# A change to a kernel

A Trainium2 kernel in raw Bass. Each change is traced through the code before it is run; then its result is given, and at the end why.

## The inputs

From the reference program:

~~~python
kernel_name = 'mk_recurrent_d2_jaxref_r8_e2d2df'
~~~

The reference program's inputs, by name, type and shape:

~~~text
L0_attn_x: float32 [2, 2048, 128]
L0_attn_Wq: float32 [128, 128]
L0_attn_bq: float32 [128]
L0_attn_Wk: float32 [128, 128]
L0_attn_bk: float32 [128]
L0_attn_Wv: float32 [128, 128]
L0_attn_bv: float32 [128]
L0_attn_Wo: float32 [128, 128]
L0_attn_bo: float32 [128]
L0_attn_rw: float32 [16, 8, 64]
L0_ffn_Wg: float32 [128, 8]
L0_ffn_W1: float32 [8, 128, 256]
L0_ffn_b1: float32 [8, 256]
L0_ffn_W2: float32 [8, 256, 128]
L0_ffn_b2: float32 [8, 128]
L1_attn_rope_cos: float32 [508, 4]
L1_attn_rope_sin: float32 [508, 4]
L1_attn_wq: float32 [128, 128]
L1_attn_wk: float32 [128, 128]
L1_attn_wv: float32 [128, 128]
L1_attn_wo: float32 [128, 128]
L1_attn_q_norm_w: float32 [8]
L1_attn_k_norm_w: float32 [8]
L1_ffn_Wg: float32 [128, 8]
L1_ffn_bg: float32 [8]
L1_ffn_W1: float32 [8, 128, 512]
L1_ffn_W2: float32 [8, 512, 128]
~~~

## The kernel

This version passes the check below. Parts that the changes do not touch are left out, as marked.

~~~python
from contextlib import ExitStack
import concourse.bass as bass
from concourse import mybir
F32 = mybir.dt.float32
BF16 = mybir.dt.bfloat16
ALU = mybir.AluOpType
ACT = mybir.ActivationFunctionType
X_AXIS = mybir.AxisListType.X
P = 128
BATCH, SEQ, D = 2, 2048, 128
TOK = BATCH * SEQ
TILES = TOK // P
CHUNK = 512
CHUNKS = TOK // CHUNK
TPC = CHUNK // P
HEADS = 16
DK = D // HEADS
PAIRS = HEADS // 2
# ... lines 19 to 22 left out
PARTS = 3
GROUPS = 4
GT = TILES // GROUPS
# ... lines 26 to 33 left out
HEAD_ROWS = 64
# ... lines 35 to 38 left out
def bc(ap, shape):
    return ap.to_broadcast(shape)
def stage_semaphores(k, ctx, stage, again=False):
    nc, taken = k.nc, []
    if not again:
        return lambda name: k.whole.enter_context(nc.semaphore(stage + name))
    def clear(failed, *_):
        if failed:
            return
        with nc.Block() as block:
            @block.gpsimd
            def _(pool):
                for semaphore in taken:
                    pool.sem_clear(semaphore)
    def sem(name):
        taken.append(ctx.enter_context(nc.semaphore(stage + name)))
        return taken[-1]
    ctx.push(clear)
    return sem
def constants(k, pool):
    cleared = k.cleared
    for ap, value in k.clear:
        pool.memset(ap, value).then_inc(k.rw_cleared, 1)
    pool.memset(k.ident[:, :], 0.0).then_inc(cleared, 1)
    pool.memset(k.identb[:, :], 0.0).then_inc(cleared, 1)
    pool.memset(k.ones[:, :], 1.0)
    pool.memset(k.before[:, :], 1.0).then_inc(cleared, 1)
    pool.memset(k.zeros[:, :], 0.0).then_inc(k.zeros_ready, 1)
    pool.iota(k.number[:, :], [[1, SLOT_TILES0]], base=0, channel_multiplier=0, allow_small_or_imprecise_dtypes=True)
# ... lines 68 to 74 stand in the diff
    for m in (k.ident, k.identb):
        pool.affine_select(out=m[:, :], in_=m[:, :], compare_op=ALU.not_equal, fill=1.0, base=0,
                           pattern=[[-1, P]], channel_multiplier=1).then_inc(cleared, 1)
    n += 2
    pool.wait_ge(cleared, n)
    pool.memset(k.pair_mask[0:FEAT, 0:DK], 1.0).then_inc(cleared, 1)
    pool.wait_ge(cleared, n + 1)
    pool.memset(k.pair_mask[FEAT:P, DK:2 * DK], 1.0).then_inc(cleared, 1)
# ... lines 83 to 89 stand in the diff
    with ExitStack() as ctx:
        sem = stage_semaphores(k, ctx, f"{tag}_")
        xc = ctx.enter_context(nc.sbuf_tensor(f"{tag}_centred", [P, TILES, D], F32))
        sq = rows if rows is not None else ctx.enter_context(nc.sbuf_tensor(f"{tag}_squares", [P, TILES, D], F32))
        st = ctx.enter_context(nc.sbuf_tensor(f"{tag}_stats", [P, 5, TILES], F32))
        total, mean, var, root, rstd = (st[:, i, :] for i in range(5))
        summed, centred, squared, varred, rooted, scaled, normed, turned, evacuated = (
            sem(n) for n in ("summed", "centred", "squared", "varred", "rooted", "scaled", "normed",
                             "turned", "evacuated"))
        block = ctx.enter_context(nc.Block())
        def tiles(g):
            return slice(g * GT, (g + 1) * GT)
        if load is not None:
            @block.sync
            def _(sp):
                if x_dram is not None:
                    k.load_gate(sp)
                    x_tiles = x_dram.rearrange("b (t p) d -> p (b t) d", p=P)
                    for g in range(GROUPS):
                        sp.dma_start(x[:, tiles(g), :], x_tiles[:, tiles(g), :]).then_inc(k.x_in[g], 16)
                load(sp)
# ... lines 111 to 134 left out
        def _(pool):
            if x_dram is not None:
                constants(k, pool)
            for g in range(GROUPS):
                pool.wait_ge(scaled, g + 1)
                nc.gpsimd.tensor_tensor(sq[:, tiles(g), :], xc[:, tiles(g), :],
                                        bc(rstd[:, tiles(g)].unsqueeze(2), [P, GT, D]), ALU.mult).then_inc(normed, 1)
# ... lines 142 to 160 left out
        def _(pe):
            if x_dram is not None:
                pe.wait_ge(k.cleared, k.identities_cleared)
            for g in range(GROUPS):
                pe.wait_ge(normed, g + 1)
                for c in (2 * g, 2 * g + 1):
                    if c >= 7:
                        pe.wait_ge(evacuated, c - 6)
                    for t in range(TPC):
                        mm = nc.tensor.transpose(bank[:, 1 + c % 7, t * P:(t + 1) * P], sq[:, c * TPC + t, :], k.ident[:, :])
# ... lines 171 to 178 left out
def keys_and_routing(k, w, r0, rows, sorted_dram, qT, num_w, den_w, corrections):
    nc = k.nc
    xnT, bank = k.xnT, k.bank
    with ExitStack() as ctx:
        sem = stage_semaphores(k, ctx, "kr_", again=True)
        sb = lambda name, shape, dt=F32: ctx.enter_context(nc.sbuf_tensor(f"kr_{name}", shape, dt))
        RING = 2
# ... lines 186 to 197 left out
        tiles = sb("tiles", [P, 3, EXPERTS])
        past = sb("past", [P, SLOT_TILES0, EXPERTS])
        at = sb("at", [P, SLOT_TILES0])
        one = sb("one", [P, TILES])
        (cleared, q_ready, k_ready, v_ready, q_out, k_out, v_out, feat_ready, feat_out, kv_done, kv_taken, kvT_ready,
         weights_out, sums_ready, sums_out, stepped, exp_ready, exped, hot_ready, counted, slot_ready) = (
            sem(n) for n in ("cleared", "q_ready", "k_ready", "v_ready", "q_out", "k_out", "v_out", "feat_ready",
                             "feat_out", "kv_done", "kv_taken", "kvT_ready", "weights_out", "sums_ready", "sums_out",
                             "stepped", "exp_ready", "exped", "hot_ready", "counted", "slot_ready"))
        scattered = k.whole.enter_context(nc.semaphore("kr_scattered"))
        block = ctx.enter_context(nc.Block())
        COUNT_BANK, P_BANK, F_BANK, KV_BANK = 0, 1, 3, 7
        U = TILES // 2
        U_BATCH = U // BATCH
# ... lines 212 to 214 left out
        def _(sp):
            k.load_late_weights(sp)
        @block.gpsimd
        def _(pool):
            pool.memset(v[:, :, :, 2 * DK + 1:32], 0.0).then_inc(cleared, 1)
            pool.memset(v[:, :, :, 2 * DK:2 * DK + 1], 1.0).then_inc(cleared, 1)
            pool.memset(eps[:, :], EPS).then_inc(cleared, 1)
            pool.memset(num_w[:, :, :, :], 0.0).then_inc(cleared, 1)
            pool.memset(den_w[:, :, :, :], 0.0).then_inc(cleared, 1)
            pool.wait_ge(k.zeros0_stored, 16 * ZERO_STORES)
            for i in range(2):
                pool.wait_ge(slot_ready, i + 1)
                for t in range(TILES):
                    pool.indirect_dma_start(sorted_dram, bass.IndirectOffsetOnAxis(ap=r0.slot[i][:, t:t + 1], axis=0),
                                            rows[:, t, :], None).then_inc(scattered, 16)
            pool.wait_ge(scattered, 16 * 2 * TILES)
        @block.tensor
        def _(pe):
            k.wait_weights(pe)
            def project(n):
                at = n * CHUNK
                x_in = xnT[:, at:at + CHUNK]
                if n:
                    pe.wait_ge(k_out, n)
                nc.tensor.matmul(bank[:, P_BANK + 3 * n % 2, :], w.Wq[:, :], x_in, start=True, stop=True).then_inc(q_ready, 1)
                if n:
                    pe.wait_ge(v_out, n)
                nc.tensor.matmul(bank[:, P_BANK + (3 * n + 1) % 2, :], w.Wk[:, :], x_in, start=True, stop=True).then_inc(k_ready, 1)
                pe.wait_ge(q_out, n + 1)
                for t in range(TPC):
                    mm = nc.tensor.matmul(bank[:, P_BANK + (3 * n + 2) % 2, t * P:(t + 1) * P], xnT[:, at + t * P:at + (t + 1) * P],
                                          w.Wv[:, :], start=True, stop=True)
                mm.then_inc(v_ready, 1)
# ... lines 248 to 466 left out
def sorted_pairs_of_experts(k, WB, r0, sorted_dram, made_dram):
    nc = k.nc
    bank = k.bank
    R = 3
    HB = HIDDEN0 // P
    FROM = (0, 4, 12, 24, 36, 48, 60, 68, SLOT_TILES0)
    NG = len(FROM) - 1
    NT = SLOT_TILES0 // TPC
    TR = 3
    with ExitStack() as ctx:
        sem = stage_semaphores(k, ctx, "ep_", again=True)
        sb = lambda name, shape, dt=F32: ctx.enter_context(nc.sbuf_tensor(f"ep_{name}", shape, dt))
# ... lines 479 to 485 left out
        block = ctx.enter_context(nc.Block())
        H_BANK, Y_BANK, T_BANK = 0, 3, 6
# ... lines 488 to 491 left out
        def _(sp):
            for g in range(NG):
                sp.dma_start(group(g), dram_tiles(sorted_dram, g)).then_inc(x_in[g], 16)
            for g in range(NG):
                sp.wait_ge(y_out, FROM[g + 1])
                sp.dma_start(dram_tiles(made_dram, g), group(g)).then_inc(made_stored, 16)
            sp.wait_ge(made_stored, 16 * NG)
# ... lines 499 to 579 left out
def queries_and_gate(k, w, r0, made_dram, qT, num_w, den_w, corrections, y):
    nc = k.nc
    bank = k.bank
    with ExitStack() as ctx:
        sem = stage_semaphores(k, ctx, "qg_", again=True)
        sb = lambda name, shape, dt=F32: ctx.enter_context(nc.sbuf_tensor(f"qg_{name}", shape, dt))
        RING = 2
# ... lines 587 to 589 left out
        product = sb("product", [P, 2, CHUNK])
        gathered = [k.whole.enter_context(nc.semaphore(f"qg_gathered{n}")) for n in range(CHUNKS)]
        (feat_ready, feat_out, sums_ready, den_out, inverted, out_ready, s_ready, s_out, scaled, summed, gate_ready, gated, added) = (
            sem(n) for n in ("feat_ready", "feat_out", "sums_ready", "den_out", "inverted", "out_ready", "s_ready", "s_out",
                             "scaled", "summed", "gate_ready", "gated", "added"))
        block = ctx.enter_context(nc.Block())
        F_BANK, N_BANK, D_BANK, S_BANK = 0, 4, 6, 7
        @block.gpsimd
        def _(pool):
            for t in range(TILES):
                for i in range(2):
                    pool.indirect_dma_start(y[i][:, t, :], None, made_dram,
                                            bass.IndirectOffsetOnAxis(ap=r0.slot[i][:, t:t + 1], axis=0)).then_inc(gathered[t // TPC], 16)
# ... lines 603 to 626 left out
            def project(n):
                pe.wait_ge(out_ready, n + 1)
                if n:
                    pe.wait_ge(s_out, n)
                for t in range(TPC):
                    mm = nc.tensor.matmul(bank[:, S_BANK, t * P:(t + 1) * P], outT[:, n % 2, t * P:(t + 1) * P], w.Wo[:, :],
                                          start=True, stop=True)
                mm.then_inc(s_ready, 1)
# ... lines 635 to 665 left out
            def gate(n):
                act.wait_ge(summed, (n + 1) * TPC)
                at = y[0][:, n * TPC:(n + 1) * TPC, :]
                nc.scalar.activation(at, at, ACT.Silu).then_inc(gate_ready, 1)
# ... lines 670 to 723 left out
    to = (k.queries, k.keys)[i][pair % 2]
    b, p = divmod(pair, PAIRS)
    for h in range(2):
        of = slice(2 * DK * p + DK * h, 2 * DK * p + DK * (h + 1))
# ... lines 728 to 733 left out
def route_and_operands(k, w, bg, rows, r, sorted_dram, slots_of, U, V):
    nc = k.nc
    bank, xnT = k.bank, k.xnT
    TG = 2
    COLS = TG * P
    NG = TOK // COLS
    GB = SEQ // COLS
    ROPED = TPC // TG
    R = 2
    QK = 2 * D
    with ExitStack() as ctx:
        sem = stage_semaphores(k, ctx, "ro_")
        sb = lambda name, shape, dt=F32: ctx.enter_context(nc.sbuf_tensor(f"ro_{name}", shape, dt))
# ... lines 747 to 752 left out
        tiles = sb("tiles", [P, 3, EXPERTS])
        past = sb("past", [P, SLOT_TILES, EXPERTS])
        at = sb("at", [P, SLOT_TILES])
        one = sb("one", [P, TILES])
# ... lines 757 to 773 left out
        block = ctx.enter_context(nc.Block())
        wide = [P, TILES, EXPERTS]
        NW = TILES * EXPERTS
        SUM_BANK, COUNT_BANK = 6, 7
        V_BANK, T_BANK = 2, 6
# ... lines 779 to 786 left out
        def _(sp):
            sp.wait_ge(scattered, 16 * TILES)
            for i, (a, b) in enumerate(SLOT_GROUPS):
                sp.dma_start(slots_of(a, b), sorted_dram[a * P:b * P, :].rearrange("(j p) d -> p j d", p=P)).then_inc(k.slots_in[i], 16)
        @block.gpsimd
        def _(pool):
            pool.wait_ge(k.zeros_stored, 16 * 8)
            pool.wait_ge(slot_ready, 1)
            for t in range(TILES):
                pool.indirect_dma_start(sorted_dram, bass.IndirectOffsetOnAxis(ap=r.slot[:, t:t + 1], axis=0),
                                        rows[:, t, :], None).then_inc(scattered, 16)
# ... lines 798 to 800 left out
            def project(g):
                if g >= 2:
                    pe.wait_ge(scaled, g - 1)
                    pe.wait_ge(v_out, g - 1)
                for t in range(TG):
                    at = g * COLS + t * P
                    nc.tensor.matmul(bank[:, first_bank(g) + t, 0:QK], xnT[:, at:at + P], w.wqkv[:, 0:QK], start=True, stop=True)
                    mm = nc.tensor.matmul(bank[:, first_bank(g) + V_BANK, t * P:(t + 1) * P], xnT[:, at:at + P], w.wqkv[:, QK:3 * D],
                                          start=True, stop=True)
                mm.then_inc(projected, 1)
# ... lines 811 to 881 left out
        def _(dve):
# ... lines 883 to 987 left out
            def remainder(g):
# ... lines 989 to 993 left out
                else:
                    for i in range(2):
                        ins = nc.vector.scalar_tensor_tensor(rest[:, g % R, i], turned_bank(g)[:, i], of_row[:, i:i + 1], of_part(g, 0)[:, i],
# ... lines 997 to 1012 left out
def sorted_experts(k, tag, W1, W2, r, made_dram, slots_of, slotsT, U):
    nc = k.nc
    bank = k.bank
    HB = r.hidden // P
    R = 3
    with ExitStack() as ctx:
        sem = stage_semaphores(k, ctx, f"{tag}_")
        sb = lambda name, shape, dt=F32: ctx.enter_context(nc.sbuf_tensor(f"{tag}_{name}", shape, dt))
# ... lines 1021 to 1026 left out
        block = ctx.enter_context(nc.Block())
        H_BANK, Y_BANK, T_BANK = 0, R, 2 * R
        T_BANKS = 8 - T_BANK
# ... lines 1030 to 1035 left out
        def _(sp):
            sp.wait_ge(rows_ready, 4)
            for pair in range(2):
                for i in range(2):
                    load_rows(k, sp, U, pair, i, (k.q_loaded, k.k_loaded)[i][pair])
            for a, b in SLOT_GROUPS:
                sp.wait_ge(y_out, b)
                sp.dma_start(made_dram[a * P:b * P, :].rearrange("(j p) d -> p j d", p=P), slots_of(a, b)).then_inc(k.made_stored, 16)
            sp.wait_ge(k.made_stored, 16 * len(SLOT_GROUPS))
        @block.tensor
        def _(pe):
            def turn(n):
# ... lines 1048 to 1051 left out
                for j in in_turn(n):
                    at = j % TPC * P
                    mm = nc.tensor.transpose(bank[:, T_BANK + n % T_BANKS, at:at + P], slot(j), k.ident[:, :])
                mm.then_inc(x_turned, 1)
            def hidden(j):
# ... lines 1057 to 1062 left out
                for i in range(HB):
                    mm = nc.tensor.matmul(bank[:, H_BANK + u, i * P:(i + 1) * P], w1[:, u, i * P:(i + 1) * P],
                                          slotsT[:, at:at + P], start=True, stop=True)
                mm.then_inc(h_ready, 1)
            def made(j):
# ... lines 1068 to 1072 left out
                for i in range(HB):
                    mm = nc.tensor.matmul(bank[:, Y_BANK + u, 0:D], hT[:, u, i * P:(i + 1) * P], w2[:, u, i * D:(i + 1) * D],
# ... lines 1075 to 1086 left out
        def _(pool):
            for par in range(2):
                pool.memset(k.queries[par][:, :], 0.0).then_inc(rows_cleared, 1)
                pool.memset(k.keys[par][:, :], 0.0).then_inc(rows_cleared, 1)
                pool.memset(k.values[par][:, :, :, DK + 1:32], 0.0).then_inc(rows_cleared, 1)
                pool.memset(k.values[par][:, :, :, DK:DK + 1], 1.0).then_inc(rows_cleared, 1)
            pool.wait_ge(rows_cleared, 8)
            for par in range(2):
                pool.memset(k.keys[par][SHIFT:SHIFT + PARTS, :], 1.0).then_inc(rows_ready, 1)
                pool.memset(k.keys[par][HEAD_ROWS + SHIFT:HEAD_ROWS + SHIFT + PARTS, :], 1.0).then_inc(rows_ready, 1)
        @block.vector
        def _(dve):
            dve.wait_ge(k.experts_in, 32)
            for j in range(SLOT_TILES):
                u = j % R
                at = dve.value_load(r.weight_at[0:1, j:j + 1], min_val=0, max_val=(EXPERTS - 1) * r.hidden)
                if j >= R:
                    dve.wait_ge(y_ready, j - R + 1)
                nc.vector.tensor_copy(w1[:, u, :], W1[:, bass.ds(at, r.hidden)]).then_inc(w1_ready, 1)
                nc.vector.tensor_copy(w2[:, u, :], W2[:, bass.ds(at, HB * D)]).then_inc(w2_ready, 1)
# ... lines 1107 to 1133 left out
def invert_sums(k, dve, pair):
    dve.wait_ge(k.sums_in[pair % 2], 16 * (SEQ // CHUNK) * (pair // 2 + 1))
    if pair >= 2:
        dve.wait_ge(k.inv_stored[pair % 2], 16 * (pair // 2))
    k.nc.vector.reciprocal(k.inverses[:, pair % 2, :], k.sums[:, pair % 2, :]).then_inc(k.inv_ready, 1)
def store_inverses(k, sp, inverses_dram, pair):
    sp.wait_ge(k.inv_ready, pair + 1)
    sp.dma_start(inverses_dram[pair].rearrange("c h (a i) -> (c h a) i", i=32), k.inverses[:, pair % 2, :]).then_inc(k.inv_stored[pair % 2], 16)
def load_inverses(k, sp, inverses_dram, scale_rows, pair):
    b, p = divmod(pair, PAIRS)
# ... lines 1144 to 1150 stand in the diff
    QC = SEQ // CHUNK
    NPAIRS = BATCH * PAIRS
    NCHUNKS = NPAIRS * QC
    S = 2 * NK
    WIDE = 2
    PER_TILE = QC // WIDE
    UNITS = 2 * TPC * PER_TILE
    HALF = CHUNK // 2
    R = 3
    MR = 4 // WIDE
    S_BANK, M_BANK, O_BANK = 0, 3, 7
    PR = 16
    G = 4
    AHEAD = 24
# ... lines 1165 to 1171 stand in the diff
        queries, keys, values = k.queries, k.keys, k.values
        probs = k.shared[:, :].rearrange("p (n t) -> p n t", n=PR)
        tops = sb("tops", [P, 2, 2 * TPC, PER_TILE])
        neg = sb("neg", [P, 2 * TPC])
        left = sb("left", [P, 2, 2 * TPC])
# ... lines 1177 to 1186 stand in the diff
        q_loaded, k_loaded = k.q_loaded, k.k_loaded
        later_keys = [sem(f"later_keys{par}") for par in range(2)]
        block = ctx.enter_context(nc.Block())
        head_of = lambda s: s // 2 % 2
        keys_of = lambda s: s // G * 2 + s % 2
        maximum_of = lambda a: (1 - head_of(a), a // (2 * QC), a // G * 2 % QC + a % 2)
        head_rows = lambda h: slice(h * HEAD_ROWS, (h + 1) * HEAD_ROWS)
# ... lines 1194 to 1199 stand in the diff
                pair, c = divmod(m, QC)
                sp.wait_ge(shift_ready, m + 1)
                if m >= 2:
# ... lines 1203 to 1205 left out
                for i in range(PARTS):
                    sp.dma_start(queries[pair % 2][SHIFT + i:P:HEAD_ROWS, c * CHUNK:(c + 1) * CHUNK].rearrange("h (t p) -> h t p", t=TPC),
                                 shiftT[2 * TPC * i:2 * TPC * (i + 1), m % 2, :]).then_inc(shift_in[m % 2], 16)
            def place_sums(n):
                pair, c = divmod(n, QC)
                b, p = divmod(pair, PAIRS)
                sp.wait_ge(sums_out, n + 1)
                if pair >= 2 and c == 0:
                    sp.wait_ge(inv_ready, pair - 1)
                for j in range(4):
                    q, h = divmod(j, 2)
                    to = 2 * DK * p + DK * h
                    at = b * SEQ + c * CHUNK + q * HALF
                    sp.dma_start(attnT[to:to + DK, at:at + HALF], sumsT[32 * j:32 * j + DK, n % SR, :]).then_inc(attn_in[b][n % 2], 16)
                sp.dma_start(k.sums[32 * c:32 * c + 32, pair % 2, :],
                             sumsT[DK:P:32, n % SR, :].rearrange("j (a i) -> j a i", a=8)).then_inc(sums_in[pair % 2], 16)
            place_shifts(0)
            for n in range(NCHUNKS):
                pair, c = divmod(n, QC)
                if n + 1 < NCHUNKS:
                    place_shifts(n + 1)
# ... lines 1227 to 1242 stand in the diff
            def before_copy():
                pool.sem_inc(copy_allowed, 1)
            def load(pair):
                before_copy()
                for h in range(2):
                    at = pair * 2 * DK + h * DK
                    nc.gpsimd.tensor_copy(values[pair % 2][:, :, h, 0:DK], V[:, :, at:at + DK]).then_inc(v_loaded, 1)
            def parts(m):
# ... lines 1251 to 1253 left out
                of = lambda i: shift[:, 0:2 * PARTS * TPC].rearrange("p (i h t) -> p i h t", h=2, i=PARTS)[:, i]
# ... lines 1255 to 1257 left out
                nc.gpsimd.tensor_copy(of(0), src).then_inc(shift_step, 1)
                pool.wait_ge(shift_step, 4 * m + 1)
                nc.gpsimd.tensor_tensor(rest[0], src, of(0), ALU.subtract).then_inc(shift_step, 1)
                pool.wait_ge(shift_step, 4 * m + 2)
                before_copy()
                nc.gpsimd.tensor_copy(of(1), rest[0]).then_inc(shift_step, 1)
                pool.wait_ge(shift_step, 4 * m + 3)
                nc.gpsimd.tensor_tensor(rest[1], rest[0], of(1), ALU.subtract).then_inc(shift_step, 1)
# ... lines 1266 to 1271 stand in the diff
            for n in range(NCHUNKS):
                pair, c = divmod(n, QC)
                if n + 1 < NCHUNKS:
                    parts(n + 1)
                if c == 0 and pair + 1 < NPAIRS:
                    if pair:
                        pool.wait_ge(p_used, n * S // G)
# ... lines 1279 to 1294 stand in the diff
            def free_bank(n, s):
                if n * S + s >= R:
                    pe.wait_ge(p_ready, n * S + s - R + 1)
            def maximum(m, a):
                pair, c = divmod(m, QC)
# ... lines 1300 to 1307 left out
                if a % WIDE == 0 and u >= MR:
                    pe.wait_ge(m_out, u - MR + 1)
                rows = head_rows(h)
                at = (c * TPC + qt) * P
                mm = nc.tensor.matmul(bank[:, unit_bank(u) + a % WIDE, :], queries[pair % 2][rows, at:at + P],
# ... lines 1313 to 1315 left out
            def score(n, s):
# ... lines 1317 to 1322 left out
                nc.tensor.matmul(bank[:, bank_of(n, s), :], keys[pair % 2][rows, at:at + P],
                                 queries[pair % 2][rows, c * CHUNK:(c + 1) * CHUNK], start=True, stop=True).then_inc(s_ready, 1)
            def weigh(n, g, half):
                pair, c = divmod(n, QC)
                if g == 0 and half == 0:
                    if c == 0:
                        pe.wait_ge(v_loaded, 2 * (pair + 1))
                    if n:
                        pe.wait_ge(sums_out, n)
                pe.wait_ge(p_ready, n * S + G * g + 3 + half)
                kt = 2 * g + half
                for j in range(4):
                    q, h = divmod(j, 2)
                    s = G * g + 2 * h + half
                    mm = nc.tensor.matmul(bank[32 * j:32 * j + 32, O_BANK, 0:HALF], values[pair % 2][:, kt, h, :],
                                          probs[:, s % PR, q * HALF:(q + 1) * HALF], start=(kt == 0), stop=(kt == NK - 1),
# ... lines 1339 to 1344 stand in the diff
                maximum(1, a)
                if a >= AHEAD - FIRST_SCORES:
                    score(0, a - (AHEAD - FIRST_SCORES))
            for n in range(NCHUNKS):
                last = n == NCHUNKS - 1
                ahead = (n + 1) * S + AHEAD
                for s in range(FIRST_SCORES, S if last else S + FIRST_SCORES):
                    score(n + s // S, s % S)
                    if ahead < NCHUNKS * S:
                        maximum(*divmod(ahead, S))
                        ahead += 1
                    g = s // G - 1
                    if s % G == 1 and g:
                        weigh(n, g, 0)
                    if s % G == 3:
# ... lines 1360 to 1367 stand in the diff
                act.wait_ge(s_ready, n * S + s + 1)
                groups = n * (S // G) + s // G + 1 - PR // G
# ... lines 1370 to 1378 stand in the diff
                nc.scalar.activation(sumsT[:, n % SR, :], bank[:, O_BANK, 0:HALF], ACT.Copy).then_inc(sums_out, 1)
            for n in range(NCHUNKS):
                for s in range(S):
# ... lines 1382 to 1387 stand in the diff
            def negate(m):
                if m:
                    dve.wait_ge(shift_ready, m)
                dve.wait_ge(m_out, (m + 1) * UNITS)
                nc.vector.tensor_reduce(neg[:, :], tops[:, m % 2], X_AXIS, ALU.max, negate=True).then_inc(neg_ready, 1)
            for m in range(NCHUNKS):
                for u in range(UNITS):
                    h, qt, kb = maximum_of(u * WIDE)
                    at = unit_bank(m * UNITS + u)
                    dve.wait_ge(m_ready, m * UNITS + u + 1)
                    nc.vector.tensor_reduce(tops[:, m % 2, h * TPC + qt, kb // WIDE:kb // WIDE + 1],
# ... lines 1399 to 1469 stand in the diff
            return ctx.enter_context(nc.sbuf_tensor(name, shape, dt))
        k, w = Core(), Core()
        k.nc = nc
        k.whole = whole
        k.bank = whole.enter_context(nc.psum_tensor("bank", [P, 8, CHUNK], F32))
        k.x = sb(whole, "x", [P, TILES, D])
        k.xnT = sb(whole, "xnT", [P, TOK])
        k.ident = sb(whole, "ident", [P, P])
# ... lines 1478 to 1483 stand in the diff
        w.norm_w = sb(whole, "norm_w", [P, 2, DK])
        w.cos = sb(whole, "cos", [P, TPC, DK // 2])
        w.sin = sb(whole, "sin", [P, TPC, DK // 2])
# ... lines 1487 to 1490 left out
        g_rows = sb(whole, "g_rows", [P, TILES, D])
        k.before = sb(whole, "before", [P, P])
# ... lines 1493 to 1498 left out
        k.stored = whole.enter_context(nc.semaphore("out_stored"))
# ... lines 1500 to 1506 left out
        r.gathered = [whole.enter_context(nc.semaphore(f"gathered{g}")) for g in range(GROUPS)]
        def gather(pool, t):
# ... lines 1509 to 1511 left out
        r.gate = sb(whole, "gate1", [P, TILES])
# ... lines 1513 to 1517 left out
        first = ExitStack()
        w.Wq, w.Wk, w.Wv = (sb(first, n, [P, D]) for n in ("Wq", "Wk", "Wv"))
        w.Wo = sb(first, "Wo", [P, D])
        w.rw = sb(first, "rw", [P, HEADS * FEAT])
# ... lines 1522 to 1531 left out
        r0.gate = [sb(first, f"pair_gate{i}", [P, TILES]) for i in range(2)]
        r0.weight_at = sb(first, "pair_weight_at", [P, SLOT_TILES0], mybir.dt.int32)
        column = lambda v: v.rearrange("(p o) -> p o", o=1)
        spread = lambda v: v.rearrange("(o n) -> o n", o=1).partition_broadcast(P)
# ... lines 1536 to 1542 left out
        late_loads = [(of_expert[:, :, 0:hidden0], a["L0_ffn_W1"].rearrange("e d h -> d e h")),
                      (of_expert[:, :, b1_at:b2_at], a["L0_ffn_b1T"].rearrange("p (e b) -> p e b", b=blocks)),
                      (of_expert[:, :, b2_at:], a["L0_ffn_b2"].partition_broadcast(P))]
        late_loads += [(of_expert[:, :, w2_at + i * D:w2_at + (i + 1) * D], a["L0_ffn_W2"][:, i * P:(i + 1) * P, :].rearrange("e p d -> p e d"))
                       for i in range(blocks)]
        late_loads += [(w.Wg1[:, :], a["L1_ffn_Wg"]), (w.bg1[:, :], spread(a["L1_ffn_bg"])),
# ... lines 1549 to 1554 stand in the diff
                           (table[:, 1:TPC, :], a[name][P - lead:ROPE, :].rearrange("(t p) f -> p t f", p=P))]
        def load_gate(sp):
            sp.dma_start(Wg0[:, :], a["L0_ffn_Wg"]).then_inc(k.gate_in, 16)
        k.load_gate = load_gate
        def load_weights(sp):
            sp.wait_ge(k.rw_cleared, len(k.clear))
            for to, of in early_loads:
                sp.dma_start(to, of).then_inc(early, 16)
# ... lines 1563 to 1569 left out
        def load_late_weights(sp):
            for to, of in late_loads:
                sp.dma_start(to, of).then_inc(late, 16)
        k.load_weights = load_weights
# ... lines 1574 to 1580 stand in the diff
        normalise(k, "ln0", Wg0, lambda pe: pe.wait_ge(k.gate_in, 16), rows=g_rows, load=k.load_weights, x_dram=a["L0_attn_x"])
        keys_and_routing(k, w, r0, g_rows, sorted0_dram, qT, num_w, den_w, corrections)
        sorted_pairs_of_experts(k, WB, r0, sorted0_dram, made0_dram)
        queries_and_gate(k, w, r0, made0_dram, qT, num_w, den_w, corrections, [g_rows, y1])
        first.close()
        k.shared = sb(whole, "experts_then_probs", [P, EXPERTS * hidden1 + n1 * D])
        W11 = k.shared[:, 0:EXPERTS * hidden1]
# ... lines 1588 to 1592 left out
        normalise(k, "ln1", w.Wg1, k.wait_late, rows=g_rows, load=load_experts)
        U = sb(whole, "operand_parts", [P, 2, PARTS, TOK], BF16)
        V = sb(whole, "attention_values", [P, SEQ // P, BATCH * D])
# ... lines 1596 to 1598 left out
        k.q_loaded, k.k_loaded = ([whole.enter_context(nc.semaphore(f"{n}_loaded{par}")) for par in range(2)] for n in ("q", "k"))
# ... lines 1600 to 1603 left out
        sorted_experts(k, "ffn1", W11, W21, r, made_dram, slots_of, k.xnT, U)
        scale_rows = U[:, 0, 0:2, :].rearrange("p a t -> p (a t)").bitcast(F32)
        inverses_dram = nc.dram_tensor("inverses_of_sums", (BATCH * PAIRS, SEQ // 256, 2, 256), F32).ap()
        k.sums = sb(whole, "sums", [P, 2, 32])
        k.inverses = sb(whole, "inverses", [P, 2, 32])
        k.attn_in = [[whole.enter_context(nc.semaphore(f"attn_in{b}{par}")) for par in range(2)] for b in range(BATCH)]
        k.sums_in, k.inv_stored, k.scales_in = ([whole.enter_context(nc.semaphore(f"{n}{par}")) for par in range(2)]
# ... lines 1611 to 1618 stand in the diff
    import concourse.bacc as _bacc
    from concourse import mybir as _mybir
    from concourse.bass_utils import run_bass_kernel_spmd as _run
# ... lines 1622 to 1632 left out
    out = nc.dram_tensor("out_dram", (BATCH, SEQ, D), F32, kind="ExternalOutput").ap()
# ... lines 1634 to 1636 left out
~~~

## The check

Each version is built for the chip and then run in the instruction-level simulator with its race detector on. The run must end, and the outputs must be finite and agree with the reference within bounds. A version can fail by a data race, a semaphore race, a deadlock, NaN or inf, wrong values, a read of memory that it has not written, or a refusal by the build. The simulator fills memory that was never written with NaN and refuses most reads of bytes that still belong to an earlier tile.

## Change 1, to the kernel above

~~~diff
--- before.py
+++ after.py
@@ -68,7 +68,8 @@
     pool.iota(k.tile_start[:, :], [[P, TILES]], base=0, channel_multiplier=0, allow_small_or_imprecise_dtypes=True)
     pool.memset(k.pair_mask[:, :], 0.0).then_inc(cleared, 1)
     pool.memset(k.weight_rank[:, :], 0.0).then_inc(cleared, 1)
-    n = 5
+    pool.memset(k.spread_sums[:, :], 0.0).then_inc(cleared, 1)
+    n = 6
     pool.wait_ge(cleared, n)
     pool.affine_select(out=k.before[:, :], in_=k.before[:, :], compare_op=ALU.is_ge, fill=0.0, base=-1,
                        pattern=[[1, P]], channel_multiplier=-1)
@@ -83,7 +84,11 @@
     pool.wait_ge(cleared, n + 2)
     for e in range(EXPERTS):
         pool.memset(k.weight_rank[:, e:e + 1], float(EXPERTS - e))
-    k.identities_cleared = n + 2
+    for j in range(4):
+        of = k.spread_sums[:, 32 * j:32 * j + 32]
+        pool.affine_select(out=of, in_=of, compare_op=ALU.not_equal, fill=1.0, base=-32 * j - DK,
+                           pattern=[[0, 32]], channel_multiplier=1).then_inc(cleared, 1)
+    k.identities_cleared = n + 6
 def normalise(k, tag, Wg, wait_gate, rows=None, load=None, x_dram=None):
     nc = k.nc
     x, xnT, bank = k.x, k.xnT, k.bank
@@ -1144,7 +1149,7 @@
     for h in range(2):
         to = 2 * DK * p + DK * h
         sp.dma_start(scale_rows[to:to + DK, b * SEQ:(b + 1) * SEQ].rearrange("e (c t) -> e c t", t=256), inverses_dram[pair, :, h, :].partition_broadcast(DK)).then_inc(k.scales_in[b], 16)
-def softmax_attention(k, U, V, attnT, scale_rows, inverses_dram, gather):
+def softmax_attention(k, w, U, V, attnT, scale_rows, inverses_dram, gather, g_rows, r, out_dram):
     nc = k.nc
     bank = k.bank
     NK = SEQ // P
@@ -1165,7 +1170,11 @@
     FIRST_SCORES = G
     COPY_AT = 4
     SR = 2 * QC
-    GATHERED = TILES // (2 * QC)
+    GATHERED = TILES // (4 * QC)
+    GATHER_FROM, GATE_FROM = QC, 6 * QC
+    LAST = NCHUNKS - QC
+    ROWS = 2 * DK * (PAIRS - 1)
+    SCALES = ((LAST - 3, range(0, 4)), (LAST - 2, range(4, 8)), (LAST - 1, range(8, 11)), (LAST, range(11, 14)))
     with ExitStack() as ctx:
         sem = stage_semaphores(k, ctx, "at_")
         sb = lambda name, shape, dt=F32: ctx.enter_context(nc.sbuf_tensor(f"at_{name}", shape, dt))
@@ -1177,10 +1186,17 @@
         shift = sb("shift", [P, P], BF16)
         shiftT = sb("shiftT", [P, 2, P], BF16)
         sumsT = sb("sumsT", [P, SR, HALF])
+        tanh = sb("tanh", [P, 2, CHUNK])
+        inv = sb("inv", [P, HALF])
+        last_rows = sb("last_rows", [P, QC, HALF])
+        product = sb("product", [P, 2, CHUNK])
         (cleared, copy_allowed, v_loaded, m_ready, m_out, neg_ready, shift_step, shift_ready, s_ready,
          p_ready, p_used, sums_out) = (
             sem(n) for n in ("cleared", "copy_allowed", "v_loaded", "m_ready", "m_out", "neg_ready", "shift_step", "shift_ready",
                              "s_ready", "p_ready", "p_used", "sums_out"))
+        gate_scaled, gate_tanh, gate_step, gate_done, spread, inverted, last_scaled, projected, gated, added = (
+            sem(n) for n in ("gate_scaled", "gate_tanh", "gate_step", "gate_done", "spread", "inverted", "last_scaled", "projected",
+                             "gated", "added"))
         shift_in, turned = ([sem(f"{n}{par}") for par in range(2)] for n in ("shift_in", "turned"))
         attn_in, sums_in, inv_ready = k.attn_in, k.sums_in, k.inv_ready
         attn_until = lambda n: 16 * 4 * (n % (NCHUNKS // BATCH) // 2 + 1)
@@ -1194,6 +1210,9 @@
         unit_bank = lambda u: M_BANK + u % MR * WIDE
         bank_of = lambda n, s: S_BANK + (n * S + s) % R
         shifts_until = lambda m: 16 * PARTS * (m // 2 + 1)
+        flat = lambda a, n: a[:, n * TPC:(n + 1) * TPC, :].rearrange("p t d -> p (t d)")
+        project_bank = lambda i: M_BANK + (i if i < QC else (3, 0, 1, 2)[i - QC])
+        spread_bank = lambda c: M_BANK + c if c < QC - 1 else S_BANK
         @block.sync
         def _(sp):
             def place_shifts(m):
@@ -1227,16 +1246,27 @@
                 if c == 0 and 1 <= pair < NPAIRS - 1:
                     sp.wait_ge(p_used, n * S // G)
                     load_rows(k, sp, U, pair + 1, 0, q_loaded[(pair + 1) % 2])
-                place_sums(n)
-                if c == 2 and pair:
+                if n < LAST:
+                    place_sums(n)
+                if c == 1 and pair:
                     store_inverses(k, sp, inverses_dram, pair - 1)
-                if n == (NPAIRS - 1) * QC:
+                if n == SCALES[0][0]:
                     for par in range(2):
                         sp.wait_ge(q_loaded[par], 16 * LOADS[0] * NPAIRS // 2)
                         sp.wait_ge(later_keys[par], 16 * LOADS[1] * (NPAIRS // 2 - 1))
                         sp.wait_ge(k.inv_stored[par], 16 * (NPAIRS // 2 - 1))
-                    for done in range(NPAIRS - 2):
-                        load_inverses(k, sp, inverses_dram, scale_rows, done)
+                for at, pairs in SCALES:
+                    if n == at:
+                        for done in pairs:
+                            load_inverses(k, sp, inverses_dram, scale_rows, done)
+                if n == LAST + 1:
+                    sp.wait_ge(k.inv_stored[0], 16 * NPAIRS // 2)
+                    load_inverses(k, sp, inverses_dram, scale_rows, NPAIRS - 2)
+            out_tiles = out_dram.rearrange("b (t p) d -> p (b t) d", p=P)
+            for i in range(BATCH * QC):
+                sp.wait_ge(added, i + 1)
+                sp.dma_start(out_tiles[:, i * TPC:(i + 1) * TPC, :], k.x[:, i * TPC:(i + 1) * TPC, :]).then_inc(k.stored, 16)
+            sp.wait_ge(k.stored, 16 * BATCH * QC)
         @block.gpsimd
         def _(pool):
             pool.memset(shift[:, :], 0.0).then_inc(cleared, 1)
@@ -1266,6 +1296,15 @@
                 pool.wait_ge(shift_step, 4 * m + 4)
                 before_copy()
                 nc.gpsimd.tensor_copy(of(2), rest[1]).then_inc(shift_ready, 1)
+            def scaltanh(g):
+                pool.wait_ge(r.gathered[g * TPC // GT], 16 * GT)
+                at = g_rows[:, g * TPC:(g + 1) * TPC, :]
+                nc.gpsimd.tensor_tensor(at, at, bc(r.gate[:, g * TPC:(g + 1) * TPC].unsqueeze(2), [P, TPC, D]), ALU.mult).then_inc(gate_scaled, 1)
+            def finish_gate(g):
+                pool.wait_ge(gate_tanh, g + 1)
+                nc.gpsimd.tensor_scalar(tanh[:, g % 2, :], tanh[:, g % 2, :], 0.5, 0.5, ALU.mult, ALU.add).then_inc(gate_step, 1)
+                pool.wait_ge(gate_step, g + 1)
+                nc.gpsimd.tensor_tensor(flat(g_rows, g), flat(g_rows, g), tanh[:, g % 2, :], ALU.mult).then_inc(gate_done, 1)
             pool.wait_ge(cleared, 1)
             load(0)
             parts(0)
@@ -1279,16 +1318,27 @@
                     load(pair + 1)
                     if 1 <= pair < NPAIRS - 1:
                         load_rows(k, pool, U, pair + 1, 1, later_keys[(pair + 1) % 2])
-                if pair >= NPAIRS - 2:
-                    first = (n - (NPAIRS - 2) * QC) * GATHERED
+                if GATHER_FROM <= n < GATHER_FROM + 4 * QC:
+                    first = (n - GATHER_FROM) * GATHERED
                     for t in range(first, first + GATHERED):
                         gather(pool, t)
+                if GATE_FROM <= n < GATE_FROM + BATCH * QC:
+                    scaltanh(n - GATE_FROM)
+                if GATE_FROM < n <= GATE_FROM + BATCH * QC:
+                    finish_gate(n - GATE_FROM - 1)
+                if n == LAST:
+                    for par in range(2):
+                        pool.wait_ge(attn_in[0][par], 16 * 4 * PAIRS * QC // 2)
+                    pool.wait_ge(k.scales_in[0], 16 * 2 * PAIRS)
+                    for i in range(QC):
+                        of = slice(i * CHUNK, (i + 1) * CHUNK)
+                        nc.gpsimd.tensor_tensor(attnT[:, of], attnT[:, of], scale_rows[:, of], ALU.mult).then_inc(k.attn_scaled, 1)
             for par in range(2):
-                pool.wait_ge(attn_in[0][par], 16 * 4 * PAIRS * QC // 2)
-            pool.wait_ge(k.scales_in[0], 16 * 2 * PAIRS)
-            for c in range(QC):
-                of = slice(c * CHUNK, (c + 1) * CHUNK)
-                nc.gpsimd.tensor_tensor(attnT[:, of], attnT[:, of], scale_rows[:, of], ALU.mult).then_inc(k.attn_scaled, 1)
+                pool.wait_ge(attn_in[1][par], 16 * 4 * (PAIRS - 1) * QC // 2)
+            pool.wait_ge(k.scales_in[1], 16 * 2 * (PAIRS - 1))
+            for i in range(QC, 2 * QC):
+                of = slice(i * CHUNK, (i + 1) * CHUNK)
+                nc.gpsimd.tensor_tensor(attnT[0:ROWS, of], attnT[0:ROWS, of], scale_rows[0:ROWS, of], ALU.mult).then_inc(k.attn_scaled, 1)
         @block.tensor
         def _(pe):
             pe.wait_ge(cleared, 1)
@@ -1339,6 +1389,32 @@
                                           tile_position=(0, 32 * j), skip_group_check=True)
                 if half == 1:
                     mm.then_inc(p_used, 1)
+            def project(i):
+                c = i - QC
+                pe.wait_ge(k.attn_scaled, i + 1)
+                if c < 0:
+                    pe.wait_ge(m_out, NCHUNKS * UNITS)
+                else:
+                    pe.wait_ge(gated, QC)
+                    pe.wait_ge(last_scaled, c + 1)
+                for t in range(TPC):
+                    at = i * CHUNK + t * P
+                    to = bank[:, project_bank(i), t * P:(t + 1) * P]
+                    if c < 0:
+                        mm = nc.tensor.matmul(to, attnT[:, at:at + P], w.woT[:, :], start=True, stop=True)
+                    else:
+                        nc.tensor.matmul(to, attnT[0:ROWS, at:at + P], w.woT[0:ROWS, :], start=True, stop=False)
+                        mm = nc.tensor.matmul(to, last_rows[:, c, t % 2 * P:(t % 2 + 1) * P], w.wo_last[:, t // 2, :],
+                                              start=False, stop=True)
+                mm.then_inc(projected, 1)
+            def spread_sums(c):
+                n = LAST + c
+                pe.wait_ge(sums_out, n + 1)
+                pe.wait_ge(gated, min(c + 1, QC))
+                nc.tensor.matmul(bank[:, spread_bank(c), 0:HALF], k.spread_sums[:, :], sumsT[:, n % SR, :], start=True, stop=True).then_inc(spread, 1)
+            ending = {(NCHUNKS - 2, 18 + 4 * i): (project, i) for i in range(QC)}
+            ending.update({(NCHUNKS - 1, 6 + 2 * c): (spread_sums, c) for c in range(QC - 1)})
+            ending.update({(NCHUNKS - 1, 16 + 5 * c): (project, QC + c) for c in range(QC - 1)})
             for a in range(S):
                 maximum(0, a)
             for a in range(AHEAD):
@@ -1360,8 +1436,13 @@
                         if g == 0:
                             weigh(n, g, 0)
                         weigh(n, g, 1)
+                    if (n, s) in ending:
+                        act_on, i = ending[n, s]
+                        act_on(i)
             for half in range(2):
                 weigh(n, S // G - 1, half)
+            spread_sums(QC - 1)
+            project(2 * QC - 1)
         @block.scalar
         def _(act):
             def exponential(n, s):
@@ -1370,9 +1451,14 @@
                 if s % G == 0 and groups > 0:
                     act.wait_ge(p_used, groups)
                 nc.scalar.activation(probs[:, s % PR, :], bank[:, bank_of(n, s), :], ACT.Exp).then_inc(p_ready, 1)
+            def gate(g):
+                act.wait_ge(gate_scaled, g + 1)
+                if g >= 2:
+                    act.wait_ge(gate_done, g - 1)
+                nc.scalar.activation(tanh[:, g % 2, :], flat(g_rows, g), ACT.Tanh, scale=0.5).then_inc(gate_tanh, 1)
             def take_sums(n):
                 act.wait_ge(p_used, (n + 1) * (S // G))
-                if n >= 2:
+                if 2 <= n < LAST + 2:
                     act.wait_ge(attn_in[(n - 2) // (NCHUNKS // BATCH)][n % 2], attn_until(n - 2))
                 if n >= SR:
                     act.wait_ge(inv_ready, (n - SR) // QC + 1)
@@ -1382,6 +1468,8 @@
                     exponential(n, s)
                     if s == COPY_AT - 1 and n:
                         take_sums(n - 1)
+                    if s == S // 2 and GATE_FROM < n <= GATE_FROM + BATCH * QC:
+                        gate(n - GATE_FROM - 1)
             take_sums(n)
         @block.vector
         def _(dve):
@@ -1399,71 +1487,33 @@
                                             bank[:, at:at + WIDE, :].rearrange("p b n -> p (b n)"), X_AXIS, ALU.max).then_inc(m_out, 1)
                     if u == 0 and m:
                         negate(m - 1)
-                    if u == 1 and m >= 3 + QC and (m - 3) % QC == 0:
-                        invert_sums(k, dve, (m - 3) // QC - 1)
+                    if u == UNITS // 2 and m >= 2 + QC and (m - 2) % QC == 0:
+                        invert_sums(k, dve, (m - 2) // QC - 1)
             negate(m)
-def finish(k, w, attnT, scale_rows, inverses_dram, g_rows, r, out_dram):
-    nc = k.nc
-    bank = k.bank
-    GB = SEQ // CHUNK
-    NG = BATCH * GB
-    NPAIRS = BATCH * PAIRS
-    R = 8
-    with ExitStack() as ctx:
-        sem = stage_semaphores(k, ctx, "fin_")
-        product = k.shared[:, 0:4 * CHUNK].rearrange("p (n t) -> p n t", n=4)
-        g_ready, projected, gated, added = (sem(n) for n in ("g_ready", "projected", "gated", "added"))
-        block = ctx.enter_context(nc.Block())
-        out_tiles = out_dram.rearrange("b (t p) d -> p (b t) d", p=P)
-        tiles = lambda n: range(n * TPC, (n + 1) * TPC)
-        @block.tensor
-        def _(pe):
-            for n in range(NG):
-                pe.wait_ge(k.attn_scaled, n + 1)
-                for t in range(TPC):
-                    at = n * CHUNK + t * P
-                    mm = nc.tensor.matmul(bank[:, n % R, t * P:(t + 1) * P], attnT[:, at:at + P], w.woT[:, :], start=True, stop=True)
-                mm.then_inc(projected, 1)
-        @block.gpsimd
-        def _(pool):
-            for par in range(2):
-                pool.wait_ge(k.attn_in[1][par], 16 * 4 * PAIRS * GB // 2)
-            pool.wait_ge(k.scales_in[1], 16 * 2 * PAIRS)
-            for n in range(GB, NG):
-                of = slice(n * CHUNK, (n + 1) * CHUNK)
-                nc.gpsimd.tensor_tensor(attnT[:, of], attnT[:, of], scale_rows[:, of], ALU.mult).then_inc(k.attn_scaled, 1)
-        @block.scalar
-        def _(act):
-            for n in range(NG):
-                if n % 2 == 0:
-                    act.wait_ge(r.gathered[n * TPC // GT], 16 * GT)
-                for t in tiles(n):
-                    ins = nc.scalar.activation(g_rows[:, t, :], g_rows[:, t, :], ACT.Silu, scale=r.gate[:, t:t + 1])
-                ins.then_inc(g_ready, 1)
-        @block.vector
-        def _(dve):
-            flat = lambda a, n: a[:, n * TPC:(n + 1) * TPC, :].rearrange("p t d -> p (t d)")
-            for n in range(NG):
-                if n == 1:
-                    invert_sums(k, dve, NPAIRS - 1)
-                dve.wait_ge(projected, n + 1)
-                dve.wait_ge(g_ready, n + 1)
-                if n >= 4:
-                    dve.wait_ge(added, n - 3)
-                nc.vector.tensor_tensor(product[:, n % 4, :], bank[:, n % R, :], flat(g_rows, n), ALU.mult).then_inc(gated, 1)
-                dve.wait_ge(gated, n + 1)
-                nc.vector.tensor_tensor(flat(k.x, n), flat(k.x, n), product[:, n % 4, :], ALU.add).then_inc(added, 1)
-        @block.sync
-        def _(sp):
-            store_inverses(k, sp, inverses_dram, NPAIRS - 1)
-            for par in range(2):
-                sp.wait_ge(k.inv_stored[par], 16 * NPAIRS // 2)
-            for pair in range(NPAIRS - 2, NPAIRS):
-                load_inverses(k, sp, inverses_dram, scale_rows, pair)
-            for n in range(NG):
-                sp.wait_ge(added, n + 1)
-                sp.dma_start(out_tiles[:, n * TPC:(n + 1) * TPC, :], k.x[:, n * TPC:(n + 1) * TPC, :]).then_inc(k.stored, 16)
-            sp.wait_ge(k.stored, 16 * NG)
+            def scale_last(c):
+                dve.wait_ge(spread, c + 1)
+                if c:
+                    dve.wait_ge(last_scaled, c)
+                nc.vector.reciprocal(inv[:, :], bank[:, spread_bank(c), 0:HALF]).then_inc(inverted, 1)
+                dve.wait_ge(inverted, c + 1)
+                nc.vector.tensor_tensor(last_rows[:, c, :], sumsT[:, (LAST + c) % SR, :], inv[:, :], ALU.mult).then_inc(last_scaled, 1)
+            def final(i):
+                dve.wait_ge(gate_done, i + 1)
+                dve.wait_ge(projected, i + 1)
+                if i >= 2:
+                    dve.wait_ge(added, i - 1)
+                nc.vector.tensor_tensor(product[:, i % 2, :], bank[:, project_bank(i), :], flat(g_rows, i), ALU.mult).then_inc(gated, 1)
+                dve.wait_ge(gated, i + 1)
+                nc.vector.tensor_tensor(flat(k.x, i), flat(k.x, i), product[:, i % 2, :], ALU.add).then_inc(added, 1)
+            for i in range(QC):
+                final(i)
+            for c in range(QC - 1):
+                scale_last(c)
+                if c:
+                    final(QC + c - 1)
+            final(2 * QC - 2)
+            scale_last(QC - 1)
+            final(2 * QC - 1)
 def build(nc, a, out):
     with ExitStack() as whole:
         def sb(ctx, name, shape, dt=F32):
@@ -1478,6 +1528,8 @@
         k.identb = sb(whole, "identb", [P, P], BF16)
         k.ones = sb(whole, "ones", [P, P])
         k.pair_mask = sb(whole, "pair_mask", [P, 2 * DK])
+        k.spread_sums = sb(whole, "spread_sums", [P, P])
+        w.wo_last = sb(whole, "wo_last", [P, 2, D])
         k.weight_rank = sb(whole, "weight_rank", [P, EXPERTS])
         w.wqkv = sb(whole, "wqkv", [P, 3 * D])
         w.woT = sb(whole, "woT", [P, D])
@@ -1549,6 +1601,7 @@
                        (w.wqkv[:, 0:D], a["L1_attn_wqT"]), (w.wqkv[:, D:2 * D], a["L1_attn_wkT"]),
                        (w.wqkv[:, 2 * D:3 * D], a["L1_attn_wvT"]), (w.woT[:, :], a["L1_attn_woT"]),
                        (w.norm_w[:, 0, :], spread(a["L1_attn_q_norm_w"])), (w.norm_w[:, 1, :], spread(a["L1_attn_k_norm_w"]))]
+        late_loads += [(w.wo_last[32 * j:32 * j + DK, j // 2, :], a["L1_attn_woT"][D - 2 * DK + j % 2 * DK:D - DK + j % 2 * DK, :]) for j in range(4)]
         lead = TPC * P - ROPE
         for table, name in ((w.cos, "L1_attn_rope_cos"), (w.sin, "L1_attn_rope_sin")):
             late_loads += [(table[lead:P, 0, :], a[name][0:P - lead, :]),
@@ -1574,7 +1627,7 @@
         k.load_late_weights = load_late_weights
         k.wait_weights = lambda eng: eng.wait_ge(early, 16 * len(early_loads))
         k.wait_late = lambda eng: eng.wait_ge(late, 16 * len(late_loads))
-        k.clear = [(w.rw[:, :], 0.0), (w.cos[:, :, :], 1.0), (w.sin[:, :, :], 0.0)]
+        k.clear = [(w.wo_last[:, :, :], 0.0), (w.rw[:, :], 0.0), (w.cos[:, :, :], 1.0), (w.sin[:, :, :], 0.0)]
         k.cleared = whole.enter_context(nc.semaphore("constants_cleared"))
         k.rw_cleared = whole.enter_context(nc.semaphore("weights_cleared"))
         k.x_in = [whole.enter_context(nc.semaphore(f"x_in{g}")) for g in range(GROUPS)]
@@ -1611,8 +1664,7 @@
                                                 for n in ("sums_in", "inv_stored", "scales_in"))
         k.inv_ready = whole.enter_context(nc.semaphore("inv_ready"))
         k.attn_scaled = whole.enter_context(nc.semaphore("attn_scaled"))
-        softmax_attention(k, U, V, k.xnT, scale_rows, inverses_dram, gather)
-        finish(k, w, k.xnT, scale_rows, inverses_dram, g_rows, r, out)
+        softmax_attention(k, w, U, V, k.xnT, scale_rows, inverses_dram, gather, g_rows, r, out)
 _TURNED = {"L1_attn_wq": "L1_attn_wqT", "L1_attn_wk": "L1_attn_wkT", "L1_attn_wv": "L1_attn_wvT", "L1_attn_wo": "L1_attn_woT"}
 def kernel(**inputs):
     import numpy as _np
~~~

### Trace

1. The diff, hunk by hunk.
- `constants`: a zero fill of `k.spread_sums`, `n` 5 to 6, four `affine_select`, `identities_cleared` n+6.
- Attention header: takes `w`, `g_rows`, `r`, `out_dram`; `GATHERED` 2, `LAST` 60, `ROWS` 112, `SCALES`.
- Buffers `tanh`, `inv`, `last_rows`, `product`; ten semaphores; `project_bank`, `spread_bank`.
- SP: sums placed only for n < 60, store at c == 1, inverses loaded at n = 57 to 61, output stores.
- Pool: gathers at n = 4 to 19, gate at 24 to 32, scaling at 60 and after the loop.
- PE: `project`, `spread_sums`, `ending`. ACT: `gate`, shorter attn wait. DVE: earlier inversion, `scale_last`, `final`.
- `finish` removed; `w.wo_last` allocated, cleared and loaded.

2. Constants. Increments before the first wait: ident, identb, before, pair_mask, weight_rank, spread_sums, which is 6. Two identity selects give 8, the pair_mask pieces 9 and 10, the four new selects 14. After `n += 2`, n+6 = 14. PE waits for 14 in ln0, so it sees the matrix complete. The select value is p - 32j - 8, so row 32j+8 is 1 in columns 32j..32j+31. The fill it reads is ordered by `wait_ge(cleared, 6)`.

3. `wo_last`. Is its zero fill before its load? `load_weights` waits `len(k.clear)`, now 4, and the late loads come in a later block. The four loads put `woT` rows 112 + 8(j%2) into rows 32j..32j+7, slot j//2. `wait_late` counts `len(late_loads)`, so it follows the growth.

4. Inversion moved. `invert_sums(p)` runs at m = 4p+6, u = 8 (p = 0 at 6, 13 at 58, 14 at 62). Could DVE stall PE for ever? Unit 8 of chunk m is issued at PE n = m-2, s = 28. The needed `place_sums(4p+3)` needs ACT's `take_sums` at n = 4p+4, s = 3, whose scores are earlier in PE order. SP reaches it in iteration 4p+3. No cycle. SP's store at n = 4p+5 waits for the inversion at m = 4p+6, fed by PE n = 4p+4, and the shift that DVE and PE need by then, 4p+4, was placed in SP iteration 4p+3.

5. `scale_rows` lies over U's query parts. Do loads at n = 57 overwrite live data? The last query load (pair 15) is issued at n = 56, and SP waits for the complete `q_loaded` at 57. `inv_stored` must reach 112 on each parity: pairs 0..13 give seven each, and pair 13 is stored earlier in the same iteration. The ranges sum to 14 pairs. Pair 14 is stored at 61, with `inv_stored[0]` awaited at 128 (eight even pairs). `scales_in[0]` totals 16·2·8 and `scales_in[1]` 16·2·7, both equal to Pool's waits. The Trainium skill's DMA page says only the full increment means landed data; each of these waits is for all of the increments issued.

6. Missing placements. `place_sums` stops after 59. Batch 1 then has 28 placements, 14 per parity, 64 each: Pool waits 16·4·7·4//2 = 896 = 64·14. `take_sums(61)` waits for placement 59; 62 and 63 skip. Are sumsT slots 4..7 free for 60..63? Their users 52..55 were awaited through `attn_in` at 54..57, and their DMA into `k.sums` through `inv_ready` ≥ 14. The slots are not rewritten afterwards.
Removing the placement also removes a brake on `place_shifts(62)` and `(63)`. The maxima of 62 end at PE n = 61, after score(61,0) in PE order, and `shift_ready` depends on them. Lines 1203 to 1205 and 1317 to 1322 are left out; the printed dependency still paces them.

7. Gather and gate. Tiles (n-4)·2 and the next cover 0..31. `g_rows` was reloaded with the sorted slots after the scatter, and their store to `made_dram` has its full `k.made_stored` count awaited by SP in the experts block, so it is free. `scaltanh(g)` waits 128 on `gathered[g//2]`, eight gathers. ACT waits `gate_scaled`, writes `tanh[g % 2]`, and for g ≥ 2 waits `gate_done` g-1, i.e. finish(g-2). The result x·(0.5·tanh(x/2)+0.5) is Silu. `Tanh` and `Exp` share a set per the skill's ScalarE page.
Does Pool's wait at n = 25+g for ACT s = 16 block ACT? `parts(n+1)` was issued first, and maxima in PE iteration n need at most `negate(n+1)`, which needs `shift_ready` n+1, i.e. parts(n). No cycle.

8. Pool at n = 60. `parts(61)` comes first, then waits for attn_in[0] = 1024 and scales_in[0] = 256. The latter is supplied by SP at 57 and 58, needing only `take_sums(58)` at ACT n = 59. Batch 0 columns are disjoint from the batch 1 DMAs still landing in attnT. `parts(62)` and `parts(63)` follow.

9. PE tail. Last maximum: `ahead` starts at 2040 for n = 62, so it ends at s = 11. Projects 0..3 at s = 18, 22, 26, 30 wait `m_out` 1024 and use banks 3..6, while scores use 0..2 and sums 7. DVE's wait inside `negate(63)` needs parts(62), which needs negate(62) and, through `turned`, place_shifts(61).
For n = 63, s runs 4..31: spreads at 6, 8, 10 and projects 4..6 at 16, 21, 26 all fall inside.

10. Banks in the tail. Spread 0, 1, 2 write banks 3, 4, 5 after `gated` 1, 2, 3, which finished reading them. Project 4 writes bank 6 after `gated` 4. Project 5 (bank 3) waits `last_scaled` 2, past reciprocal 0; project 6 (bank 4) waits 3, project 7 (bank 5) waits 4. Spread 3 writes bank 0: does ACT still read it? `sums_out` 64 is incremented after all of ACT's exponentials. No collision of the kind the skill's PSUM page warns of.

11. DVE order against PE: final 0..3; scale 0; scale 1, final 4; scale 2, final 5; final 6; scale 3; final 7. PE: spread 0..2, project 4 (scale 0), 5 (scale 1), 6 (scale 2), spread 3, project 7 (scale 3). Each wait looks backwards. Pool's last products need pair 14's scale, from SP at 61. `product[i % 2]` reuse waits `added` i-1; `inv` reuse waits `last_scaled` c.

12. Arithmetic. In sumsT, block j = 2q+h holds eight values, the sum in row 8, zeros above. The spread matmul gives the sum on all 32 rows, nonzero everywhere, so the reciprocal is finite. Tile t takes columns t%2 and `wo_last` slot t//2, nonzero only for q = t//2. Rows 0:112 of attnT plus this cover all 128. Accumulation: start on the first, stop on the second, closed before the next tile; a later start clears bits, not data.

13. Space. New bytes per partition: 4096 + 1024 + 4096 + 4096 + 512 + 1024 = 14848. The full total cannot be formed from the printed lines, nor can the semaphore total, which grows by six net. Output stores wait `added` i+1 and `k.stored` 128.

14. Weighing. No fault is found. The riskiest access is the inverse load over U at n = 57, closed by `sp.wait_ge(q_loaded[par], 16 * LOADS[0] * NPAIRS // 2)`; next is bank 0 in spread 3, closed by `pe.wait_ge(sums_out, n + 1)`. What remains is SBUF or semaphore space and the left-out lines. The forecast is a pass.

Verdict before the run: it passes the check (chance of passing: 82 in 100).

### Result

The version passed the check. It also gave the right result on a Trainium2 chip.

## Why change 1 passed

A near version failed with a data race:

~~~text
PsumBankConflict: PSUM bank conflict (core 0): PE WRITE(bank) and the earlier PE WRITE(bank) both use PSUM bank 6, partitions 0-31, and nothing orders them: the earlier instruction is PE instruction #9826 and engine PE is only synchronized with PE instructions through #9811. PSUM collision: two Tensor Engine matmuls from different row tiles (stationary operands at SBUF partitions 0 and 64, tiling mode 64x128) write the same PSUM bank quadrant (partitions 0-127 and 0-127) without ordering. The PE array runs different row tiles of one tiling mode concurrently; on trn2 this is NRT error 1004 (PSUM_COLLISION) at 4 or more fp32 columns per matmul and silently wrong sums at 1-2 columns.
[cut]
~~~

From that version to this one (the hunks that bear on the fault; one other is left out):

~~~diff
--- before.py
+++ after.py
@@ -1404,7 +1404,6 @@
                         mm = nc.tensor.matmul(to, attnT[:, at:at + P], w.woT[:, :], start=True, stop=True)
                     else:
-                        q = t // 2 * HEAD_ROWS
                         nc.tensor.matmul(to, attnT[0:ROWS, at:at + P], w.woT[0:ROWS, :], start=True, stop=False)
-                        mm = nc.tensor.matmul(to, last_rows[q:q + HEAD_ROWS, c, t % 2 * P:(t % 2 + 1) * P], w.wo_last[q:q + HEAD_ROWS, :],
+                        mm = nc.tensor.matmul(to, last_rows[:, c, t % 2 * P:(t % 2 + 1) * P], w.wo_last[:, t // 2, :],
                                               start=False, stop=True)
                 mm.then_inc(projected, 1)
@@ -1531,5 +1530,5 @@
         k.pair_mask = sb(whole, "pair_mask", [P, 2 * DK])
         k.spread_sums = sb(whole, "spread_sums", [P, P])
-        w.wo_last = sb(whole, "wo_last", [P, D])
+        w.wo_last = sb(whole, "wo_last", [P, 2, D])
         k.weight_rank = sb(whole, "weight_rank", [P, EXPERTS])
         w.wqkv = sb(whole, "wqkv", [P, 3 * D])
@@ -1603,5 +1602,5 @@
                        (w.wqkv[:, 2 * D:3 * D], a["L1_attn_wvT"]), (w.woT[:, :], a["L1_attn_woT"]),
                        (w.norm_w[:, 0, :], spread(a["L1_attn_q_norm_w"])), (w.norm_w[:, 1, :], spread(a["L1_attn_k_norm_w"]))]
-        late_loads += [(w.wo_last[32 * j:32 * j + DK, :], a["L1_attn_woT"][D - 2 * DK + j % 2 * DK:D - DK + j % 2 * DK, :]) for j in range(4)]
+        late_loads += [(w.wo_last[32 * j:32 * j + DK, j // 2, :], a["L1_attn_woT"][D - 2 * DK + j % 2 * DK:D - DK + j % 2 * DK, :]) for j in range(4)]
         lead = TPC * P - ROPE
         for table, name in ((w.cos, "L1_attn_rope_cos"), (w.sin, "L1_attn_rope_sin")):
~~~

The riskiest place is the last pair's part of `project`, where two matmuls accumulate into each `P`-wide slice of one bank. The second reads `last_rows[:, c, ...]` and `w.wo_last[:, t // 2, :]`, all 128 partitions. The unwanted half adds nothing, because the clear fills `wo_last` with 0.0 and slot `j // 2` receives weight rows for only two of the four blocks. The first matmul starts at partition 0 with 112 rows, so neither one uses the 64-row mode.

The near version sliced both operands with `q = t // 2 * HEAD_ROWS`. For t = 0, 1 the stationary operand starts at partition 0, for t = 2, 3 at partition 64, and all four t write the same bank. The message says exactly this: bank 6, stationary partitions 0 and 64, tiling mode 64x128, unordered. Bank 6 is `project_bank(4)`. The message does not give the t values; the pair is likely the second matmuls of t = 1 and t = 2.

The rule is in the message and on the PSUM page: different row tiles of one tiling mode must not write one bank quadrant unordered, and the chip does not arbitrate. Disjoint columns do not help. This version also ran correctly on the chip; no chip run of the near version is shown.

The trace in hindsight. The forecast was right. Step 12 came nearest: it used the full-height operands and the zero-padded slot `t // 2`, but only for arithmetic. No step asked which row tile each matmul occupies, so the risk that the near version met was never tested; step 10 compared banks between stages only. Recounted and correct: 14 `cleared` increments, 896 for `attn_in[1]`, 256 and 224 for `scales_in`, 14848 bytes. Step 6 named left-out lines around `place_shifts` and `score`; step 13 could not form the space or semaphore totals. The build and run settle that both fit and that the tail ends without a deadlock or a race found by the simulator.

To carry over. When a change slices a matmul's stationary operand at partitions 0 and 64 with 64 rows, check whether both row tiles write one PSUM bank without a wait between them, even at disjoint columns. Reading all 128 partitions against zero-filled weights, as here, avoids the separate row tiles.
